# A change to a kernel

A Trainium2 kernel in raw Bass. Each change is traced through the code before it is run; then its result is given, and at the end why.

## The inputs

From the reference program:

~~~python
kernel_name = 'mk_decoder_preln_d1_seqx_r8_b1c0e4'
~~~

The reference program's inputs, by name, type and shape:

~~~text
x: float32 [16, 128, 256]
ctx_2048: float32 [16, 128, 256]
L0_attn_W_qkv: float32 [256, 768]
L0_attn_b_qkv: float32 [768]
L0_attn_W_out: float32 [256, 256]
L0_attn_b_out: float32 [256]
L0_xattn_Wh: float32 [2, 128, 128]
L0_xattn_wg_w: float32 [256, 256]
L0_xattn_wo_w: float32 [256, 256]
L0_xattn_gn_gamma: float32 [256]
L0_xattn_gn_beta: float32 [256]
L0_ffn_W_up: float32 [256, 256]
L0_ffn_W_down: float32 [256, 256]
L0_ffn_W_gate: float32 [8, 256]
L0_ffn_W_expert: float32 [256, 256]
~~~

## The kernel

This version passes the check below. Parts that the changes do not touch are left out, as marked.

~~~python
from contextlib import ExitStack
import concourse.bass as bass
from concourse import mybir
ALU = mybir.AluOpType
ACT = mybir.ActivationFunctionType
F32 = mybir.dt.float32
F32R = mybir.dt.float32r
BF16 = mybir.dt.bfloat16
AX_X = mybir.AxisListType.X
P = 128
LN_EPS = 1e-5
GN_EPS = 1e-3
# ... lines 13 to 16 left out
def kernel_body(nc, x, ctx_in, first_in, w_qkv, const_in, weights_in, mask_in, out):
    B, S, D = x.shape
    KT = D // P
    TPC = 2
    NC = B // TPC
    TOK = TPC * P
# ... lines 23 to 26 left out
    NU = P // ROWS
# ... lines 28 to 34 left out
    with ExitStack() as ctx:
        def sb(name, shape, dt=F32):
            return ctx.enter_context(nc.sbuf_tensor(name, shape, dt))
        def pb(name):
            return ctx.enter_context(nc.psum_tensor(name, [P, 512], F32))
        def sem(name):
            return ctx.enter_context(nc.semaphore(name))
        def pair(name, shape):
            return sb(name + "_hi", shape, F32R), sb(name + "_lo", shape, F32R)
        x_all = sb("x_all", [P, NC, TPC * D])
        v_all = sb("v_all", [P, NC, KT, TOK])
        wT_all = sb("wT_all", [P, KT, NC, TOK])
        v_early = [sb(f"v_early{n}", [P, KT, TOK]) for n in range(3)]
        first_sb = sb("first_sb", [P, P + 2 * KT + P // DH])
        parity = sb("parity", [P, 2])
        wqkv_raw = sb("wqkv_raw", [P, KT, 3 * D])
        wqkv = pair("wqkv", [P, KT, 3 * D])
        const_sb = sb("const_sb", list(const_in.shape))
        w_raw = sb("w_raw", [P, 2 * W2 + STEPS * PART])
        wag = pair("wag", [P, 2, KT, D])
# ... lines 55 to 60 stand in the diff
            sb(n, [P, TPC]) for n in ("minus_half", "minus_one", "ln_eps", "gn_eps"))
        hn = sb("hn", [P, TPC, D])
        hT = pair("hT", [P, KT, TOK])
        kT = sb("kT", [P, KT, TOK])
        qT = sb("qT", [P, KT, TOK])
        k_two = sb("k_two", [P, KT, 2, TOK])
        v_tok = sb("v_tok", [P, 2, TPC, PAIRS, VW])
        bv_two = sb("bv_two", [P, TPC * D])
        v_pairs = sb("v_pairs", [P, TPC, NW, 2, PAIRS, VW])
# ... lines 70 to 74 left out
        attT = pair("attT", [P, KT, TOK])
        x1n = sb("x1n", [P, TPC, D])
        x1nT_sets = [pair(f"x1nT{n}", [P, KT, TOK]) for n in range(4)]
        qpT = sb("qpT", [P, KT, TOK])
        bn1, bn2 = (sb(f"bn{n}", [P, TPC, 6]) for n in (1, 2))
        mv1, mv2 = (sb(f"mv{n}", [P, TPC, 2]) for n in (1, 2))
        rs1, rs2 = (sb(f"rs{n}", [P, TPC]) for n in (1, 2))
        neg1 = sb("neg1", [P, TPC])
        ve1, ve2 = (sb(f"ve{n}", [P, TPC]) for n in (1, 2))
        def norm_set(m):
            return tuple(sb(f"{n}{m}", [P, TPC, w] if w else [P, TPC]) for n, w in
# ... lines 86 to 96 stand in the diff
        ldiff, esec, eden, einv, rw = (
            [sb(f"{m}{n}", [P, TPC]) for n in range(2)] for m in ("ldiff", "esec", "eden", "einv", "rw"))
        def third_of(buffer, n, r):
            return buffer[:, :, :].rearrange("p a b -> p (a b)")[:, n * 2 * D:(n + 1) * 2 * D].rearrange(
                "p (a b) -> p a b", a=r)
        def sixth_of(n, r):
            return w_raw[:, n * 2 * D:(n + 1) * 2 * D].rearrange("p (a b) -> p a b", a=r)
        on = sixth_of(0, TPC), sixth_of(1, TPC)
        yT = sixth_of(2, KT), sixth_of(3, KT)
        z_full = sixth_of(4, KT), sixth_of(5, KT)
        x2n = third_of(wqkv_raw, 0, TPC), third_of(wqkv_raw, 1, TPC)
        moe = third_of(wqkv_raw, 2, TPC)
        zT = ((third_of(wqkv[0], 0, KT), third_of(wqkv[0], 1, KT)),
              (third_of(wqkv[0], 2, KT), third_of(wqkv[1], 0, KT)))
# ... lines 111 to 116 stand in the diff
            elif c == NC - 2:
                parts = hT
# ... lines 119 to 124 stand in the diff
        bv_sb = const_sb[:, 0:D]
        bout_sb = const_sb[:, D:2 * D]
        decay = const_sb[:, 2 * D:2 * D + KT * P]
        wh_sb = const_sb[:, 3 * D:4 * D].rearrange("p (h e) -> p h e", h=KT)
        whT_sb = const_sb[:, 4 * D:5 * D].rearrange("p (h e) -> p h e", h=KT)
        gb_sb = const_sb[:, 5 * D:5 * D + 2 * KT]
        mask_sel = mask_sb[:, 0:P]
        mask = mask_sb[:, P:P + WINDOW]
        def part_of(packed, first, width):
            return tuple(p.rearrange("p a b -> p (a b)")[:, first:first + KT * width]
                         .rearrange("p (k n) -> p k n", k=KT) for p in (packed[0][:, :, :], packed[1][:, :, :]))
        wout = tuple(p[:, 0] for p in wag)
        wg = tuple(p[:, 1] for p in wag)
# ... lines 138 to 141 left out
        u_bank = [pb(f"u_bank{n}") for n in range(NU)]
        o_bank = pb("o_bank")
        g_bank = [pb("g_bank0"), pb("g_bank1")]
        c_bank = pb("c_bank")
        ld_x0, ld_x1, ld_x2, ld_x, ld_ctx0, ld_ctx, ld_first, ld_wk, ld_wq, ld_wv, ld_mask, ld_const, ld_wag, ld_w = map(
            sem, "ld_x0 ld_x1 ld_x2 ld_x ld_ctx0 ld_ctx ld_first ld_wk ld_wq ld_wv ld_mask ld_const ld_wag ld_w".split())
        zeros_set, small_set, pool_const, first_keys, parity_set, bv_twice = map(
            sem, "zeros_set small_set pool_const first_keys parity_set bv_twice".split())
        wqkv_hi, wqkv_lo, wag_hi, wag_lo, later_hi, later_lo = map(
            sem, "wqkv_hi wqkv_lo wag_hi wag_lo later_hi later_lo".split())
        gram_ps, gram_sb_done, gram_hi, gram_lo = map(sem, "gram_ps gram_sb_done gram_hi gram_lo".split())
# ... lines 153 to 160 stand in the diff
        max_sb, sub_sb, exp_sb, pT_sb, rsum_sb, att_sb = map(sem, "max_sb sub_sb exp_sb pT_sb rsum_sb att_sb".split())
        kh_dma, vh_dma = map(sem, "kh_dma vh_dma".split())
        ag1, pe1, ps1, nm1, hn_sb, xb_sb = map(sem, "ag1 pe1 ps1 nm1 hn_sb xb_sb".split())
        ag2, pe2, ps2, x1n_sb = map(sem, "ag2 pe2 ps2 x1n_sb".split())
# ... lines 165 to 171 stand in the diff
        x2nT_hi, x2nT_lo, uT_hi, uT_lo = map(sem, "x2nT_hi x2nT_lo uT_hi uT_lo".split())
        top_sb, ld_sb, es_sb, ed_sb, ei_sb, rw_sb, moe_sb, dn_sb, out_sb = map(
            sem, "top_sb ld_sb es_sb ed_sb ei_sb rw_sb moe_sb dn_sb out_sb".split())
        em_sb, last_sb, st_out = map(sem, "em_sb last_sb st_out".split())
        mask_ps, mask_full_sb, mask_laid = map(sem, "mask_ps mask_full_sb mask_laid".split())
        out_dram = out.rearrange("(c t) s d -> s c t d", t=TPC)
        x_dram = x.rearrange("(c t) s d -> s c t d", t=TPC)
        def tiles(ap):
            return ap.rearrange("p (t d) -> p t d", t=TPC)
        def halves(bank, n=512):
            return bank[:, 0:n].rearrange("p (k n) -> p k n", k=KT)
        def gate(engine, c, k, done):
            engine.tensor_tensor(z_full[c % 2][:, k, :], yT[c % 2][:, k, :], wT_all[:, k, c, :],
                                 ALU.mult).then_inc(done, 1)
# ... lines 186 to 192 stand in the diff
        block = ctx.enter_context(nc.Block())
        @block.sync
        def _(sp):
            sp.dma_start(tiles(x_all[:, 0, :]), x_dram[:, 0]).then_inc(ld_x0, 16)
            w_dram = w_qkv.rearrange("(k p) n -> p k n", p=P)
            def load_wqkv(m, landed):
                at = slice(m * D, (m + 1) * D)
                sp.dma_start(wqkv_raw[:, :, at], w_dram[:, :, at]).then_inc(landed, 16)
            load_wqkv(1, ld_wk)
# ... lines 202 to 207 left out
            sp.dma_start(v_all[:, 0:3, :, :], ctx_in.rearrange("c p k n -> p c k n")[:, 0:3]).then_inc(ld_ctx0, 16)
            sp.dma_start(x_all[:, 3:NC, :].rearrange("p c (t d) -> p c t d", t=TPC), x_dram[:, 3:NC]).then_inc(ld_x, 16)
            def spread_keys(c):
                sp.wait_ge(k_sb, c + 1)
# ... lines 212 to 215 left out
            def spread_values(c):
                sp.wait_ge(vt_sb, c + 1)
# ... lines 218 to 228 left out
            sp.dma_start(v_all[:, 3:NC, :, :], ctx_in.rearrange("c p k n -> p c k n")[:, 3:NC]).then_inc(ld_ctx, 16)
# ... lines 230 to 244 left out
        def _(pool):
# ... lines 246 to 256 left out
            def norm1(c):
# ... lines 258 to 260 left out
                pool.tensor_tensor(neg1[:, :], mv1[:, :, 0], minus_one[:, :], ALU.mult).then_inc(nm1, 1)
# ... lines 262 to 264 left out
                for t in range(TPC):
                    pool.tensor_scalar(hn[:, t, :], x_all[:, c, t * D:(t + 1) * D], neg1[:, t:t + 1], rs1[:, t:t + 1],
                                       ALU.add, ALU.mult).then_inc(hn_sb, 1)
# ... lines 268 to 272 left out
            def split_later(s):
# ... lines 274 to 277 left out
                pool.tensor_tensor(later[1][:, s, :], raw, later[0][:, s, :].bitcast(F32),
                                   ALU.subtract).then_inc(later_lo, 1)
# ... lines 280 to 287 left out
            def split_wag(m):
# ... lines 289 to 291 left out
                pool.tensor_tensor(wag[1][:, m], raw, wag[0][:, m].bitcast(F32), ALU.subtract).then_inc(wag_lo, 1)
# ... lines 293 to 296 left out
            def attention(i):
# ... lines 298 to 302 left out
                if i == 0:
                    pool.wait_ge(gram_sb_done, 1)
                    pool.tensor_copy(gram[0][:, :, :], gram_sb[:, :, :]).then_inc(gram_hi, 1)
                    pool.wait_ge(gram_hi, 1)
                    pool.tensor_tensor(gram[1][:, :, :], gram_sb[:, :, :], gram[0][:, :, :].bitcast(F32),
                                       ALU.subtract).then_inc(gram_lo, 1)
# ... lines 309 to 315 left out
            def norm2(c):
                rsqrt(c, mv2, ve2, rs2, ag2, pe2, ps2, ln_eps)
            def scale_and_shift(c, tensors, nm, pe, ps, sh, eps):
                _, mv, ve, rs, neg_mean, shift = tensors[c % 2]
                pool.tensor_tensor(ve[:, :], mv[:, :, 1], eps[:, :], ALU.add).then_inc(pe, 1)
                pool.tensor_tensor(neg_mean[:, :], mv[:, :, 0], minus_one[:, :], ALU.mult).then_inc(nm, 1)
# ... lines 322 to 325 left out
                pool.tensor_tensor(shift[:, :], neg_mean[:, :], rs[:, :], ALU.mult).then_inc(sh, 1)
# ... lines 327 to 333 left out
            norm2(6)
            norm2(7)
# ... lines 336 to 400 left out
        def _(act):
            act.dma_start(first_sb[:, :], first_in).then_inc(ld_first, 16)
            act.dma_start(mask_sb[:, :], mask_in).then_inc(ld_mask, 16)
            def copy_out(bank, dst, done):
                act.activation(dst, halves(bank), ACT.Copy).then_inc(done, 1)
            def hT_out(c, bank):
                act.wait_ge(hT_ps, c + 1)
                copy_out(bank, hT[0][:, :, :], hT_hi)
            def k_out(c, bank):
                act.wait_ge(k_ps, c + 1)
                for k in range(KT):
                    last = act.activation(kT[:, k, :], halves(bank)[:, k, :], ACT.Identity,
                                          bias=bqk_sb[:, KT + k:KT + k + 1])
                last.then_inc(k_sb, 1)
            def q_out(c, bank):
                act.wait_ge(q_ps, c + 1)
                for k in range(KT):
                    last = act.activation(qT[:, k, :], halves(bank)[:, k, :], ACT.Identity,
                                          bias=bqk_sb[:, k:k + 1])
                last.then_inc(q_sb, 1)
# ... lines 421 to 423 left out
                act.activation(p[:, :, :, :], p[:, :, :, :], ACT.Exp, scale=ATT_SCALE).then_inc(exp_sb, 1)
            def lay_mask(i, j):
                act.wait_ge(pT_sb, NU * i + j + 1)
                act.activation(u_bank[j][:, :], mask_full[:, :], ACT.Copy).then_inc(mask_laid, 1)
            def probsT_out(i, j):
                act.wait_ge(pT_ps, NU * i + j + 1)
                act.activation(probsT[j][:, :], u_bank[j][:, :], ACT.Copy).then_inc(pT_sb, 1)
            def gate_out(c, bank):
                act.activation(wT_all[:, :, c, :], halves(bank), ACT.Relu).then_inc(w_sb, 1)
# ... lines 433 to 439 stand in the diff
                probsT_out(i, 0)
                exps(i, 2)
                q_out(i + 1, g_bank[0])
                probsT_out(i, 1)
                exps(i, 3)
                probsT_out(i, 2)
                probsT_out(i, 3)
                if i + 2 < NC:
                    hT_out(i + 2, u_bank[0])
                if i == 0:
                    act.wait_ge(gram_ps, 1)
                    act.activation(gram_sb[:, :, :], halves(c_bank, KT * P), ACT.Copy).then_inc(gram_sb_done, 1)
                else:
                    act.wait_ge(x1nT_ps, i)
                    copy_out(u_bank[1], x1nT_of(i - 1)[0], x1nT_hi)
# ... lines 455 to 468 left out
                if i > IN_PASS:
                    act.wait_ge(qp_ps, i)
                    copy_out(g_bank[0], qpT[:, :, :], qp_sb)
# ... lines 472 to 474 left out
                copy_out(o_bank, attT[0][:, :, :], attT_hi)
                if gated:
                    act.wait_ge(qp_ps, i)
                    copy_out(g_bank[1], qpT[:, :, :], qp_sb)
            act.wait_ge(zeros_set, 1)
            act.activation(exp_warm[:, :], zeros[:, 0:1], ACT.Exp)
            def wqkv_part(m, landed):
                at = slice(m * D, (m + 1) * D)
                act.wait_ge(landed, 16)
                act.activation(wqkv[0][:, :, at], wqkv_raw[:, :, at], ACT.Copy).then_inc(wqkv_hi, 1)
# ... lines 485 to 487 left out
            act.activation(mask_full[:, :], c_bank[:, :], ACT.Copy).then_inc(mask_full_sb, 1)
# ... lines 489 to 493 left out
            act.wait_ge(k_sb, 1)
            act.wait_ge(parity_set, 1)
            act.activation(k_two[:, :, 1, :], kT[:, :, :], ACT.Copy, scale=parity[:, 1:2]).then_inc(first_keys, 1)
# ... lines 497 to 500 left out
            def y_out(c, k, bank):
                act.activation(yT[c % 2][:, k, :], halves(bank)[:, k, :], ACT.Identity, scale=gb_sb[:, k:k + 1],
# ... lines 503 to 512 left out
            def z_hi(c):
                act.activation(zT[c % 2][0], z_full[c % 2], ACT.Copy).then_inc(zT_hi, 1)
            def u_hi(c, bank):
                act.activation(uT[c % 2][0], halves(bank), ACT.Relu).then_inc(uT_hi, 1)
            def exp_out(c):
                act.activation(esec[c % 2][:, :], ldiff[c % 2][:, :], ACT.Exp).then_inc(es_sb, 1)
            def moe_out(c, banks):
                for t, bank in enumerate(banks):
                    act.activation(moe[:, t, :], bank[:, 0:D], ACT.Copy,
                                   scale=rw[c % 2][:, t:t + 1]).then_inc(moe_sb, 1)
            def attT_half(t, bank):
                act.wait_ge(attT_ps, NC + t)
                act.activation(attT[0][:, :, t * P:(t + 1) * P], halves(bank)[:, :, t * P:(t + 1) * P],
                               ACT.Copy).then_inc(attT_hi, 1)
            act.wait_ge(kp_ps, 1)
            copy_out(g_bank[0], kT[:, :, :], kp_sb)
            exps(NC - 1, 0)
            exps(NC - 1, 1)
            probsT_out(NC - 1, 0)
            act.wait_ge(vx_ps, 4)
# ... lines 533 to 547 stand in the diff
            act.wait_ge(w_ps, 3)
            gate_out(2, g_bank[0])
            act.wait_ge(x1nT_ps, 8)
# ... lines 551 to 558 stand in the diff
            gate_out(4, g_bank[0])
            act.wait_ge(sh3, 1)
            on_out(0, o_bank)
            act.wait_ge(w_ps, 6)
            gate_out(5, u_bank[3])
            act.wait_ge(sh3, 2)
            on_out(1, u_bank[1])
            act.wait_ge(yT_ps, 1)
            y_out(0, 0, u_bank[2])
            y_out(0, 1, u_bank[2])
# ... lines 569 to 574 stand in the diff
            act.wait_ge(yT_ps, 2)
            y_out(1, 0, u_bank[2])
            y_out(1, 1, u_bank[2])
            act.wait_ge(sh3, 4)
            on_out(3, o_bank)
            act.wait_ge(w_ps, 8)
            gate_out(7, u_bank[3])
            act.wait_ge(yT_ps, 3)
            y_out(2, 0, u_bank[2])
            y_out(2, 1, u_bank[2])
# ... lines 585 to 590 stand in the diff
            z_hi(2)
            act.wait_ge(yT_ps, 4)
            y_out(3, 0, u_bank[2])
            y_out(3, 1, u_bank[2])
            act.wait_ge(sh4, 1)
            x2n_out(0, 0, x2n0_sb)
            act.wait_ge(z1_sb, 4)
            act.wait_ge(z_ps, 2)
            z_hi(3)
            act.wait_ge(x2nT_ps, 1)
            copy_out(u_bank[3], x2nT[0][0], x2nT_hi)
# ... lines 602 to 613 left out
            copy_out(u_bank[3], x2nT[1][0], x2nT_hi)
# ... lines 615 to 619 left out
            on_out(6, c_bank)
# ... lines 621 to 627 left out
            copy_out(u_bank[3], x2nT[0][0], x2nT_hi)
# ... lines 629 to 641 left out
            copy_out(u_bank[3], x2nT[1][0], x2nT_hi)
# ... lines 643 to 647 left out
            on_out(7, o_bank)
# ... lines 649 to 663 left out
            copy_out(u_bank[3], x2nT[0][0], x2nT_hi)
# ... lines 665 to 682 left out
            copy_out(u_bank[3], x2nT[1][0], x2nT_hi)
# ... lines 684 to 690 left out
            copy_out(u_bank[3], x2nT[0][0], x2nT_hi)
# ... lines 692 to 698 left out
            copy_out(u_bank[3], x2nT[1][0], x2nT_hi)
# ... lines 700 to 706 left out
        def _(dve):
# ... lines 708 to 713 left out
            def normalize(c, src, dst, mv, rs, ps, done):
                dve.wait_ge(ps, c + 1)
                for t in range(TPC):
                    dve.tensor_scalar(dst[:, t, :], src(t), mv[:, t, 0:1], rs[:, t:t + 1],
                                      ALU.subtract, ALU.mult).then_inc(done, 1)
            def x_tile(c):
                return lambda t: x_all[:, c, t * D:(t + 1) * D]
            def lo_of(bank, parts, done):
                dve.tensor_tensor(parts[1][:, :, :], halves(bank), parts[0][:, :, :].bitcast(F32),
                                  ALU.subtract).then_inc(done, 1)
            def hT_split(c, bank):
                dve.wait_ge(hT_hi, c + 1)
                lo_of(bank, hT, hT_lo)
            def soften(i, j):
# ... lines 728 to 732 left out
                dve.tensor_tensor(probs[j][:, :, :, :].rearrange("p u h k -> p (u h) k"), bank,
                                  rowmax[:, j, :].unsqueeze(2).broadcast_to([P, TPC * KT * 2, WINDOW]),
                                  ALU.subtract).then_inc(sub_sb, 1)
            def v_out(c, bank):
# ... lines 737 to 741 left out
                    dve.wait_ge(bv_twice, TPC)
                dve.tensor_tensor(v_tok[:, :, :, :, 0:DH].rearrange("p h t j d -> p h (t j) d"),
                                  bank[:, :].rearrange("p (a h d) -> p h a d", h=2, d=DH),
                                  bv_two[:, :].rearrange("p (a h d) -> p h a d", h=2, d=DH),
                                  ALU.add).then_inc(vt_sb, 1)
            def att_out(i, t, bank):
                o = bank[:, 0:HEADS * VW].rearrange("p (h v) -> p h v", v=VW)
                dve.reciprocal(rsum[:, t, :], o[:, :, DH]).then_inc(rsum_sb, 1)
                dve.wait_ge(rsum_sb, TPC * i + t + 1)
# ... lines 751 to 756 stand in the diff
                norm_stats(x_tile(c), bn1, mv1, ag1)
            def norm2(c):
                normalize(c, x_tile(c), x1n, mv2, rs2, ps2, x1n_sb)
            def norm2_stats(c):
                dve.wait_ge(x1_sb, c + 1)
                norm_stats(x_tile(c), bn2, mv2, ag2)
            def add_attention(c, bank):
                dve.wait_ge(y_ps, c + 1)
                dve.wait_ge(xb_sb, TPC * (c + 1))
                dve.tensor_tensor(x_all[:, c, :], bank[:, :], x_all[:, c, :], ALU.add).then_inc(x1_sb, 1)
            def attention(i):
                for j in range(3):
                    soften(i, j)
                if i == 0:
                    dve.wait_ge(ld_x2, 16)
                    norm1_stats(2)
                else:
                    add_attention(i - 1, g_bank[1])
                    norm2_stats(i - 1)
                soften(i, 3)
# ... lines 777 to 782 stand in the diff
                    dve.wait_ge(x1nT_hi, i)
                    lo_of(u_bank[1], x1nT_of(i - 1), x1nT_lo)
                for t in range(TPC):
                    dve.wait_ge(pv_ps, TPC * i + t + 1)
                    att_out(i, t, O_BANKS[t])
                if i == 0:
                    dve.wait_ge(ld_x, 16)
                if i + 3 < NC:
                    norm1_stats(i + 3)
                dve.wait_ge(attT_hi, i + 1)
                lo_of(o_bank, attT, attT_lo)
            def norm1(c):
                normalize(c, x_tile(c), hn, mv1, rs1, ps1, hn_sb)
            def wqkv_part(n, m, landed):
# ... lines 797 to 799 left out
                dve.tensor_tensor(wqkv[1][:, :, at], wqkv_raw[:, :, at], wqkv[0][:, :, at].bitcast(F32),
                                  ALU.subtract).then_inc(wqkv_lo, 1)
# ... lines 802 to 815 left out
            dve.wait_ge(k_sb, 1)
            dve.wait_ge(parity_set, 1)
            dve.tensor_scalar(k_two[:, :, 0, :], kT[:, :, :], parity[:, 0:1], None, ALU.mult).then_inc(first_keys, 1)
            dve.wait_ge(ld_const, 16)
            v_out(0, o_bank)
# ... lines 821 to 829 left out
            def x2n_out(c, t, done):
                mv, rs = norm_x2[c % 2][1], norm_x2[c % 2][3]
                dve.tensor_scalar(x2n[c % 2][:, t, :], x_all[:, c, t * D:(t + 1) * D], mv[:, t, 0:1], rs[:, t:t + 1],
                                  ALU.subtract, ALU.mult).then_inc(done, 1)
            def u_lo(c, bank):
                dve.scalar_tensor_tensor(out=uT[c % 2][1], in0=halves(bank), scalar=0.0, in1=uT[c % 2][0].bitcast(F32),
                                         op0=ALU.max, op1=ALU.subtract).then_inc(uT_lo, 1)
            def route(c, banks):
# ... lines 838 to 840 left out
                dve.tensor_tensor(ldiff[c % 2][:, :], top[c % 2][:, :, 1], top[c % 2][:, :, 0],
                                  ALU.subtract).then_inc(ld_sb, 1)
            def weigh(c):
# ... lines 844 to 848 left out
                for t in range(TPC):
                    last = dve.scalar_tensor_tensor(out=rw[c % 2][:, t:t + 1], in0=es[:, t:t + 1],
                                                    scalar=inv[:, t:t + 1], in1=inv[:, t:t + 1],
                                                    op0=ALU.mult, op1=ALU.add)
                last.then_inc(rw_sb, 1)
            def add_down(c, bank):
                dve.tensor_tensor(x_all[:, c, :], bank[:, :], x_all[:, c, :], ALU.add).then_inc(dn_sb, 1)
            def add_experts(c, banks):
                for t, bank in enumerate(banks):
                    xt = x_all[:, c, t * D:(t + 1) * D]
                    last = dve.scalar_tensor_tensor(out=xt, in0=bank[:, 0:D], scalar=rw[c % 2][:, t:t + 1], in1=xt,
                                                    op0=ALU.mult, op1=ALU.add)
                last.then_inc(em_sb, 1)
# ... lines 862 to 869 stand in the diff
                dve.tensor_tensor(attT[1][:, :, at], halves(bank)[:, :, at], attT[0][:, :, at].bitcast(F32),
                                  ALU.subtract).then_inc(attT_lo, 1)
            def add_half(t, bank):
                xt = x_all[:, NC - 1, t * D:(t + 1) * D]
                dve.wait_ge(y_ps, NC + t)
                dve.wait_ge(xb_sb, TPC * NC)
                dve.tensor_tensor(xt, bank[:, 0:D], xt, ALU.add).then_inc(x1_sb, 1)
            def stats_half(t):
                dve.wait_ge(x1_sb, NC + t)
                dve.bn_stats(bn2[:, t, :], x_all[:, NC - 1, t * D:(t + 1) * D])
            soften(NC - 1, 0)
            soften(NC - 1, 1)
            soften(NC - 1, 2)
# ... lines 883 to 895 stand in the diff
            dve.wait_ge(x1nT_hi, 7)
            lo_of(u_bank[2], x1nT_of(6), x1nT_lo)
            attT_lo_half(1, u_bank[0])
            add_half(0, o_bank)
            stats_half(0)
            add_half(1, g_bank[1])
            stats_half(1)
# ... lines 903 to 919 stand in the diff
            o_stats(1, u_bank[1])
            dve.wait_ge(o_ps, 3)
            dve.wait_ge(on_sb, 2)
            o_stats(2, c_bank)
            dve.wait_ge(yT_sb, 1)
            dve.wait_ge(w_sb, 1)
            gate(dve, 0, 0, z0d_sb)
            dve.wait_ge(yT_sb, 2)
            gate(dve, 0, 1, z1_sb)
            dve.wait_ge(o_ps, 4)
            o_stats(3, o_bank)
            dve.wait_ge(zT_hi, 1)
            z_lo(dve, 0, zTd_lo)
            dve.wait_ge(o_ps, 5)
# ... lines 934 to 936 left out
            dve.wait_ge(w_sb, 2)
# ... lines 938 to 946 left out
            dve.wait_ge(o_ps, 6)
# ... lines 948 to 967 left out
            o_stats(6, c_bank)
# ... lines 969 to 985 left out
            add_down(0, c_bank)
# ... lines 987 to 995 left out
            add_down(1, c_bank)
# ... lines 997 to 999 left out
            o_stats(7, o_bank)
# ... lines 1001 to 1018 left out
            add_down(2, c_bank)
# ... lines 1020 to 1031 left out
            add_down(3, c_bank)
# ... lines 1033 to 1046 left out
            add_down(4, c_bank)
# ... lines 1048 to 1062 left out
            add_down(5, c_bank)
# ... lines 1064 to 1085 left out
            add_down(6, o_bank)
            dve.wait_ge(em_sb, 2)
            for t, bank in enumerate((c_bank, u_bank[3])):
# ... lines 1089 to 1091 left out
        def _(pe):
            def turn(bank, src, done):
                for k in range(KT):
                    for t in range(TPC):
                        last = pe.matmul(bank[:, k * TOK + t * P:k * TOK + t * P + P],
                                         src[:, t, k * P:(k + 1) * P], ident, start=(k == t == 0), stop=True,
                                         is_transpose=True, skip_group_check=True)
                last.then_inc(done, 1)
            def features(bank, w, col, srcT, done, lo=None, of=range(KT)):
                for wn, sn in ((0, 0), (1, 0), (0, 1)):
                    if sn == 1 and lo is not None:
                        pe.wait_ge(*lo)
                    for f in of:
                        for k in range(KT):
                            last = pe.matmul(bank[:, f * TOK:(f + 1) * TOK],
                                             w[wn][:, k, col + f * P:col + (f + 1) * P], srcT[sn][:, k, :],
                                             start=(f == wn == sn == k == 0), stop=(sn == 1 and k == KT - 1),
                                             skip_group_check=True)
                if f == KT - 1:
                    last.then_inc(done, 1)
            def tokens(banks, srcT, w, width, col, done, lo=None, of=range(TPC)):
                for sn, wn in ((0, 0), (0, 1), (1, 0)):
                    if sn == 1 and lo is not None:
                        pe.wait_ge(*lo)
                    for t in of:
                        bank, at = banks[t]
                        for k in range(KT):
                            last = pe.matmul(bank[:, at:at + width], srcT[sn][:, k, t * P:(t + 1) * P],
                                             w[wn][:, k, col:col + width], start=(at == sn == wn == k == 0),
                                             stop=(sn == 1 and k == KT - 1), skip_group_check=True)
# ... lines 1122 to 1124 left out
            def mask_product(bank):
                return pe.matmul(bank[:, :], mask_sel, mask.unsqueeze(1).broadcast_to([P, 512 // WINDOW, WINDOW]),
                                 start=True, stop=False, skip_group_check=True)
            def scores(i):
# ... lines 1129 to 1133 left out
                pe.wait_ge(q_sb, i + 1)
                for t in range(TPC):
                    for k in range(KT):
                        for j in range(NU):
                            rows = slice(ROWS * j, ROWS * (j + 1))
                            for w in range(NW):
                                at = t * P + w * WINDOW
                                last = pe.matmul(
                                    u_bank[j][WINDOW * w:WINDOW * (w + 1), (t * KT + k) * P:(t * KT + k + 1) * P],
                                    qT[rows, k, at:at + WINDOW], k_two[rows, k, :, at:at + WINDOW],
                                    start=False, stop=True, skip_group_check=True)
                last.then_inc(s_ps, 1)
            def turn_probs(i, j):
                pe.wait_ge(exp_sb, NU * i + j + 1)
                for u in range(TPC * KT):
                    last = pe.matmul(u_bank[j][:, u * P:(u + 1) * P],
                                     probs[j][:, u, :, :].rearrange("p h k -> p (h k)"), ident,
                                     start=(u == 0), stop=True, is_transpose=True, skip_group_check=True)
# ... lines 1152 to 1155 left out
            def values(i, t, bank):
                for j in range(NU):
                    for k in range(KT):
                        pair = k * NU + j
                        for w in range(NW):
                            at = (t * KT + k) * P + WINDOW * w
                            last = pe.matmul(
                                bank[WINDOW * w:WINDOW * (w + 1), pair * 2 * VW:(pair + 1) * 2 * VW],
                                probsT[j][:, at:at + WINDOW], v_pairs[:, t, w, :, pair, :],
                                start=True, stop=True)
                last.then_inc(pv_ps, 1)
            def attention_turn(bank, i=NC - 1):
                for t in range(TPC):
                    pe.wait_ge(att_sb, TPC * i + t + 1)
                    for k in range(KT):
                        mm = pe.transpose(bank[:, k * TOK + t * P:k * TOK + t * P + P],
                                          att[:, t, k * P:(k + 1) * P], ident)
                mm.then_inc(attT_ps, 1)
            def attention_half(t, bank):
                pe.wait_ge(att_sb, TPC * (NC - 1) + t + 1)
                for k in range(KT):
                    mm = pe.transpose(bank[:, k * TOK + t * P:k * TOK + t * P + P], att[:, t, k * P:(k + 1) * P], ident)
                mm.then_inc(attT_ps, 1)
            def cross_queries(c, bank, lo=None):
                srcT = x1nT_of(c)
                for gn, xn in ((0, 0), (1, 0), (0, 1)):
                    if xn == 1 and lo is not None:
                        pe.wait_ge(*lo)
                    for h in range(KT):
                        last = pe.matmul(bank[:, h * TOK:(h + 1) * TOK], gram[gn][:, h, :], srcT[xn][:, h, :],
                                         start=(gn == xn == h == 0), stop=(xn == 1), skip_group_check=True)
                last.then_inc(qp_ps, 1)
            def cross_keys(bank):
                for h in range(KT):
                    last = pe.matmul(bank[:, h * TOK:(h + 1) * TOK], gram_sb[:, h, :], v_all[:, NC - 1, h, :],
                                     start=True, stop=True)
                last.then_inc(kp_ps, 1)
            def cross_products(c, left, right):
                for t in range(TPC):
                    for h in range(KT):
                        last = pe.matmul(c_bank[:, h * P:(h + 1) * P], left[:, h, t * P:(t + 1) * P],
                                         right[:, h, t * P:(t + 1) * P], start=(c == t == h == 0), stop=True,
                                         skip_group_check=True)
                last.then_inc(sc_ps, 1)
            def cross_scores(c):
                pe.wait_ge(qp_sb, c + 1)
                if c == 0:
                    pe.wait_ge(gram_sb_done, 1)
                if c == 3:
                    pe.wait_ge(ld_ctx, 16)
                cross_products(c, v_all[:, c], qpT)
            def last_cross_scores():
                cross_products(NC - 1, kT, x1nT_full)
            def cross_values(c, bank):
                for h in range(KT):
                    for t in range(TPC):
# ... lines 1212 to 1222 stand in the diff
                    pe.matmul(bank[:, 0:KT * P], zeros[:, 0:P], zeros[:, 0:KT * P], start=True, stop=True,
# ... lines 1224 to 1231 stand in the diff
                if 1 < i <= IN_PASS + 1:
                    pe.wait_ge(w_sb, i - 1)
                features(g_bank[0], wqkv, D, hT, k_ps, (hT_lo, i + 2))
                if i == 0:
                    pe.wait_ge(ld_const, 16)
                    pe.wait_ge(mask_full_sb, 1)
                    for h in range(KT):
                        mm = pe.matmul(c_bank[:, h * P:(h + 1) * P], whT_sb[:, h, :], whT_sb[:, h, :],
                                       start=True, stop=True)
                    mm.then_inc(gram_ps, 1)
                if i > 0:
                    pe.wait_ge(wag_lo, 1)
                    pe.wait_ge(attT_hi, i)
                    if i > 1:
                        pe.wait_ge(qp_sb, i - 1)
                    tokens(both(g_bank[1]), attT, wout, D, 0, y_ps, (attT_lo, i))
                turn_probs(i, 0)
                pe.wait_ge(k_sb, i + 2)
                features(g_bank[0], wqkv, 0, hT, q_ps)
                turn_probs(i, 1)
                if i > 0:
                    pe.wait_ge(x1_sb, i)
                tokens(both(g_bank[1]), hT, wqkv, D, 2 * D, v_ps)
                if i < 2:
                    pe.wait_ge(q_sb, i + 2)
                    if i == 0:
# ... lines 1258 to 1263 stand in the diff
                    pe.wait_ge(pT_sb, NU * i + 1)
                    turn(u_bank[0], hn, hT_ps)
                if i > 0:
                    pe.wait_ge(pT_sb, NU * i + 2)
                    pe.wait_ge(x1n_sb, TPC * i)
                    turn(u_bank[1], x1n, x1nT_ps)
                values_wait(i)
                values(i, 0, O_BANKS[0])
                pe.wait_ge(vt_sb, i + 2)
                values(i, 1, O_BANKS[1])
                gated = 0 < i <= IN_PASS
                if i == 1:
                    pe.wait_ge(va_sb, 3)
                if i == 0:
                    pe.wait_ge(va_sb, 1)
                    cross_values(1, g_bank[0])
                if gated:
                    pe.wait_ge(wag_lo, 2)
                    pe.wait_ge(q_sb, i + 2)
                    pe.wait_ge(x1nT_hi, i)
                    features(g_bank[0], wg, 0, x1nT_of(i - 1), w_ps, (x1nT_lo, i))
                if i > IN_PASS:
                    pe.wait_ge(q_sb, i + 2)
                    pe.wait_ge(x1nT_hi, i)
                    cross_queries(i - 1, g_bank[0], (x1nT_lo, i))
                attention_turn(o_bank, i)
# ... lines 1290 to 1296 left out
            mask_product(c_bank).then_inc(mask_ps, 1)
# ... lines 1298 to 1301 left out
            turn(g_bank[0], hn, hT_ps)
            stay_awake(FILL, o_bank)
            pe.wait_ge(wqkv_hi, 1)
            pe.wait_ge(wqkv_lo, 1)
            pe.wait_ge(hT_hi, 1)
            features(g_bank[1], wqkv, D, hT, k_ps, (hT_lo, 1))
            pe.wait_ge(wqkv_lo, 2)
            features(g_bank[0], wqkv, 0, hT, q_ps)
            pe.wait_ge(wqkv_lo, 3)
            tokens(both(o_bank), hT, wqkv, D, 2 * D, v_ps)
            pe.wait_ge(hn_sb, 2 * TPC)
            pe.wait_ge(k_sb, 1)
            turn(g_bank[1], hn, hT_ps)
# ... lines 1315 to 1317 left out
            pe.wait_ge(qp_sb, 6)
            cross_keys(g_bank[0])
            pe.wait_ge(attT_hi, 7)
            tokens(both(g_bank[1]), attT, wout, D, 0, y_ps, (attT_lo, 7))
            turn_probs(NC - 1, 0)
            cross_values(3, o_bank)
            turn_probs(NC - 1, 1)
            pe.wait_ge(kp_sb, 1)
            cross_values(4, g_bank[0])
            cross_scores(5)
            turn_probs(NC - 1, 2)
            turn_probs(NC - 1, 3)
            pe.wait_ge(va_sb, 4)
            cross_values(7, o_bank)
            pe.wait_ge(pT_sb, 32)
            pe.wait_ge(vh_dma, 16 * 2 * NW * NC)
# ... lines 1334 to 1346 stand in the diff
            tokens([(o_bank, 0), (g_bank[1], 0)], attT, wout, D, 0, y_ps, (attT_lo, 9), of=(1,))
            pe.wait_ge(x1nT_hi, 7)
            cross_queries(6, u_bank[1], (x1nT_lo, 7))
            features(g_bank[0], wg, 0, x1nT_of(2), w_ps)
# ... lines 1351 to 1368 stand in the diff
            turn(u_bank[2], on[0], yT_ps)
            cross_out(3, o_bank)
            pe.wait_ge(w_sb, 4)
            features(u_bank[0], wg, 0, x1nT_of(6), w_ps)
            pe.wait_ge(yT_sb, 2)
            turn(u_bank[2], on[1], yT_ps)
            pe.wait_ge(w_sb, 5)
            cross_out(4, g_bank[0])
            pe.wait_ge(zT_hi, 1)
            pe.wait_ge(later_lo, STEPS)
            pe.wait_ge(x1_sb, 9)
            tokens(both(g_bank[1]), zT[0], wo, D, 0, z_ps, (zTd_lo, 1))
            pe.wait_ge(w_sb, 6)
# ... lines 1382 to 1386 left out
            cross_out(6, c_bank)
            pe.wait_ge(yT_sb, 6)
            turn(u_bank[2], on[1], yT_ps)
            cross_out(7, o_bank)
# ... lines 1391 to 1413 left out
            tokens(both(c_bank), uT[0], wdn, D, 0, dn_ps, (uT_lo, 1))
# ... lines 1415 to 1419 left out
            tokens(both(c_bank), uT[1], wdn, D, 0, dn_ps, (uT_lo, 2))
# ... lines 1421 to 1432 left out
            tokens(both(c_bank), uT[0], wdn, D, 0, dn_ps, (uT_lo, 3))
# ... lines 1434 to 1440 left out
            tokens(both(c_bank), uT[1], wdn, D, 0, dn_ps, (uT_lo, 4))
# ... lines 1442 to 1448 left out
            tokens(both(c_bank), uT[0], wdn, D, 0, dn_ps, (uT_lo, 5))
# ... lines 1450 to 1457 left out
            tokens(both(c_bank), uT[1], wdn, D, 0, dn_ps, (uT_lo, 6))
# ... lines 1459 to 1469 left out
            tokens(both(o_bank), uT[0], wdn, D, 0, dn_ps)
            pe.wait_ge(dn_sb, 6)
            pe.wait_ge(uT_hi, 8)
            for t in range(TPC):
                tokens([(c_bank, 0), (u_bank[3], 0)], uT[1], wdn, D, 0, dn_ps, (uT_lo, 8), of=(t,))
def kernel(**inputs):
# ... lines 1476 to 1496 left out
    decay = (dm / np.sqrt(np.float32(hd))).transpose(2, 0, 1).reshape(P, -1).astype(np.float32)
# ... lines 1498 to 1505 left out
    arrays = {
# ... lines 1507 to 1511 left out
        "const": np.concatenate([
            rows(b_qkv[2 * d:]), rows(a["L0_attn_b_out"]), decay,
# ... lines 1514 to 1529 left out
~~~

## The check

Each version is built for the chip and then run in the instruction-level simulator with its race detector on. The run must end, and the outputs must be finite and agree with the reference within bounds. A version can fail by a data race, a semaphore race, a deadlock, NaN or inf, wrong values, a read of memory that it has not written, or a refusal by the build. The simulator fills memory that was never written with NaN and refuses most reads of bytes that still belong to an earlier tile.

## Change 1, to the kernel above

~~~diff
--- before.py
+++ after.py
@@ -55,6 +55,7 @@
         later = pair("later", [P, STEPS, PART])
         gram_sb = sb("gram_sb", [P, KT, P])
         gram = pair("gram", [P, KT, P])
+        aT = gram
         mask_sb = sb("mask_sb", [P, P + WINDOW], BF16)
         zeros = sb("zeros", [P, 2 * P], BF16)
         minus_half, minus_one, ln_eps, gn_eps = (
@@ -86,11 +87,9 @@
                          (("bn", 6), ("mv", 2), ("ve", 0), ("rs", 0), ("neg_mean", 0), ("shift", 0)))
         norm_o = norm_set("_o0"), norm_set("_o1")
         norm_x2 = norm_set("_x0"), norm_set("_x1")
-        dec = sb("dec", [P, KT * P])
-        dabs = sb("dabs", [P, KT * P])
         exp_warm = sb("exp_warm", [P, 1])
         mask_full = sb("mask_full", [P, 512])
-        aT = sb("aT", [P, KT, P])
+        v_split = [pair(f"v_split{n}", [P, KT, TOK]) for n in range(3)]
         x1nT_last = pair("x1nT_last", [P, KT, TOK])
         x2nT_0 = pair("x2nT_0", [P, KT, TOK])
         top = [sb(f"top{n}", [P, TPC, 8]) for n in range(2)]
@@ -111,6 +110,13 @@
         uT = (third_of(wqkv[1], 1, KT), third_of(wqkv[1], 2, KT)), (attT[0][:, :, :], attT[1][:, :, :])
         x2nT = tuple((a[:, :, :], b[:, :, :]) for a, b in (x2nT_0, x1nT_sets[0]))
         x1nT_full = qT[:, :, :]
+        def v_pair(c):
+            if c < 3:
+                return v_split[c][0][:, :, :], v_split[c][1][:, :, :]
+            if c < 6:
+                hi, lo = ((0, 1), (2, 3), (4, 5))[c - 3]
+                return third_of(wqkv[hi // 3], hi % 3, KT), third_of(wqkv[lo // 3], lo % 3, KT)
+            return wout if c == 6 else (x2nT_0[0][:, :, :], x2nT_0[1][:, :, :])
         def x1nT_of(c):
             if c == NC - 1:
                 parts = x1nT_last
@@ -119,6 +125,7 @@
             else:
                 parts = x1nT_sets[max(0, c - IN_PASS)]
             return parts[0][:, :, :], parts[1][:, :, :]
+        dec, dabs = hn[:, 0, :], hn[:, 1, :]
         ident = first_sb[:, 0:P]
         bqk_sb = first_sb[:, P:P + 2 * KT]
         block_rows = first_sb[:, P + 2 * KT:P + 2 * KT + P // DH]
@@ -153,8 +160,8 @@
         hT_ps, k_ps, q_ps, v_ps, attT_ps, y_ps = map(sem, "hT_ps k_ps q_ps v_ps attT_ps y_ps".split())
         x1nT_ps, w_ps, qp_ps, vx_ps, sc_ps = map(sem, "x1nT_ps w_ps qp_ps vx_ps sc_ps".split())
         s_ps, pT_ps, pv_ps = map(sem, "s_ps pT_ps pv_ps".split())
-        k_sb, q_sb, vt_sb, x1_sb, w_sb, qp_sb, va_sb, vd_sb = map(
-            sem, "k_sb q_sb vt_sb x1_sb w_sb qp_sb va_sb vd_sb".split())
+        k_sb, q_sb, vt_sb, x1_sb, w_sb, qp_sb, va_sb = map(
+            sem, "k_sb q_sb vt_sb x1_sb w_sb qp_sb va_sb".split())
         kp_ps, kp_sb, xf_sb = map(sem, "kp_ps kp_sb xf_sb".split())
         hT_hi, hT_lo, attT_hi, attT_lo, x1nT_hi, x1nT_lo = map(
             sem, "hT_hi hT_lo attT_hi attT_lo x1nT_hi x1nT_lo".split())
@@ -165,7 +172,8 @@
         ag3, nm3, pe3, ps3, sh3, on_sb = map(sem, "ag3 nm3 pe3 ps3 sh3 on_sb".split())
         ag4, nm4, pe4, ps4, sh4, x2n0_sb, x2nd_sb, x2na_sb = map(
             sem, "ag4 nm4 pe4 ps4 sh4 x2n0_sb x2nd_sb x2na_sb".split())
-        dec_sb, abs_sb, aT_sb = map(sem, "dec_sb abs_sb aT_sb".split())
+        dec_sb, abs_sb, aT_hi, aT_lo = map(sem, "dec_sb abs_sb aT_hi aT_lo".split())
+        vs_hi, vs_lo = map(sem, "vs_hi vs_lo".split())
         o_ps, yT_ps, z_ps, x2nT_ps, up_ps, ex_ps, dn_ps = map(sem, "o_ps yT_ps z_ps x2nT_ps up_ps ex_ps dn_ps".split())
         yT_sb, z0p_sb, z0d_sb, z1_sb, zT_hi, zTd_lo, zTp_lo, x2_sb = map(
             sem, "yT_sb z0p_sb z0d_sb z1_sb zT_hi zTd_lo zTp_lo x2_sb".split())
@@ -186,7 +194,8 @@
         def z_lo(engine, c, done):
             engine.tensor_tensor(zT[c % 2][1], z_full[c % 2], zT[c % 2][0].bitcast(F32),
                                  ALU.subtract).then_inc(done, 1)
-        VALUE_ORDER = (0, 1, 2, 3, 4, 5, 7, 6)
+        VALUE_ORDER = (0, 1, 2, 3, 4, 7, 5, 6)
+        SPLIT_ORDER = (0, 1, 2, 4, 7, 5, 3, 6)
         O_BANKS = (o_bank, g_bank[1])
         WAKE = 21
         FILL = 5
@@ -433,7 +442,16 @@
             def early_values(c, bank):
                 act.wait_ge(vx_ps, c + 1)
                 copy_out(bank, v_early[c][:, :, :], va_sb)
+            def whole_hi(c, copied):
+                act.wait_ge(va_sb, copied)
+                whole = v_early[c][:, :, :] if c < len(v_early) else v_all[:, c, :, :]
+                act.activation(v_pair(c)[0], whole, ACT.Copy).then_inc(vs_hi, 1)
+            def bank_hi(c, bank):
+                act.wait_ge(vx_ps, VALUE_ORDER.index(c) + 1)
+                act.activation(v_pair(c)[0], halves(bank), ACT.Copy).then_inc(vs_hi, 1)
             def attention(i):
+                if 2 <= i < 2 + len(v_early):
+                    whole_hi(i - 2, i - 1)
                 exps(i, 0)
                 k_out(i + 1, g_bank[0])
                 exps(i, 1)
@@ -533,15 +551,17 @@
             copy_out(o_bank, v_all[:, 3, :, :], va_sb)
             exps(NC - 1, 2)
             probsT_out(NC - 1, 1)
+            bank_hi(4, g_bank[0])
             exps(NC - 1, 3)
             probsT_out(NC - 1, 2)
             probsT_out(NC - 1, 3)
+            bank_hi(7, o_bank)
             attT_half(0, g_bank[0])
             act.wait_ge(x1nT_ps, 7)
             copy_out(u_bank[2], x1nT_of(6)[0], x1nT_hi)
             attT_half(1, u_bank[0])
-            act.wait_ge(vx_ps, 7)
-            copy_out(u_bank[3], v_all[:, 5, :, :], va_sb)
+            bank_hi(5, u_bank[3])
+            whole_hi(3, 4)
             act.wait_ge(qp_ps, 7)
             act.wait_ge(sc_ps, 6)
             copy_out(u_bank[1], qpT[:, :, :], qp_sb)
@@ -551,8 +571,8 @@
             copy_out(u_bank[2], x1nT_full, xf_sb)
             act.wait_ge(xf_sb, 1)
             act.activation(x1nT_of(7)[0], x1nT_full, ACT.Copy).then_inc(x1nT_hi, 1)
-            act.wait_ge(vx_ps, 8)
-            copy_out(u_bank[3], v_all[:, 6, :, :], va_sb)
+            act.wait_ge(y_ps, 9)
+            bank_hi(6, u_bank[3])
             act.wait_ge(w_ps, 4)
             gate_out(3, u_bank[0])
             act.wait_ge(w_ps, 5)
@@ -569,6 +589,7 @@
             act.wait_ge(w_ps, 7)
             gate_out(6, u_bank[0])
             act.wait_ge(z1_sb, 1)
+            act.wait_ge(o_ps, 4)
             z_hi(0)
             act.wait_ge(sh3, 3)
             on_out(2, c_bank)
@@ -585,6 +606,7 @@
             act.wait_ge(sh3, 5)
             on_out(4, g_bank[0])
             act.wait_ge(z1_sb, 2)
+            act.wait_ge(o_ps, 5)
             z_hi(1)
             act.wait_ge(z1_sb, 3)
             act.wait_ge(z0p_sb, 1)
@@ -751,6 +773,10 @@
                 dve.tensor_tensor(att[:, t, :].rearrange("p (h d) -> p h d", d=DH), o[:, :, 0:DH],
                                   rsum[:, t, :].unsqueeze(2).broadcast_to([P, HEADS, DH]),
                                   ALU.mult).then_inc(att_sb, 1)
+            def values_lo(c, whole):
+                hi, lo = v_pair(c)
+                dve.wait_ge(vs_hi, SPLIT_ORDER.index(c) + 1)
+                dve.tensor_tensor(lo, whole, hi.bitcast(F32), ALU.subtract).then_inc(vs_lo, 1)
             def norm1_stats(c):
                 if c == 0:
                     dve.wait_ge(ld_x0, 16)
@@ -777,6 +803,8 @@
                 if i > 0:
                     norm2(i - 1)
                 v_out(i + 1, g_bank[1])
+                if 2 <= i < 2 + len(v_early):
+                    values_lo(i - 2, v_early[i - 2][:, :, :])
                 if i + 2 < NC:
                     hT_split(i + 2, u_bank[0])
                 if i > 0:
@@ -862,8 +890,6 @@
             def add_last_down(t, bank):
                 xt = x_all[:, NC - 1, t * D:(t + 1) * D]
                 dve.tensor_tensor(xt, bank[:, 0:D], xt, ALU.add).then_inc(last_sb, 1)
-            def values_out(c, bank):
-                dve.tensor_copy(v_all[:, c, :, :], halves(bank)).then_inc(vd_sb, 1)
             def attT_lo_half(t, bank):
                 at = slice(t * P, (t + 1) * P)
                 dve.wait_ge(attT_hi, NC + t)
@@ -883,13 +909,11 @@
             soften(NC - 1, 3)
             add_attention(6, g_bank[1])
             norm2_stats(6)
-            dve.wait_ge(vx_ps, 5)
-            values_out(4, g_bank[0])
-            dve.wait_ge(vx_ps, 6)
-            values_out(7, o_bank)
+            values_lo(4, halves(g_bank[0]))
+            norm2(6)
             dve.wait_ge(pv_ps, 15)
             att_out(NC - 1, 0, u_bank[1])
-            norm2(6)
+            values_lo(7, halves(o_bank))
             dve.wait_ge(pv_ps, 16)
             att_out(NC - 1, 1, g_bank[1])
             attT_lo_half(0, g_bank[0])
@@ -903,17 +927,23 @@
             dve.drain()
             for t in range(TPC):
                 dve.bn_aggr(mv2[:, t, :], bn2[:, t, :]).then_inc(ag2, 1)
+            values_lo(5, halves(u_bank[3]))
             norm2(7)
+            values_lo(3, v_all[:, 3, :, :])
             dve.wait_ge(x1nT_hi, 8)
             dve.tensor_tensor(x1nT_of(7)[1], x1nT_full, x1nT_of(7)[0].bitcast(F32), ALU.subtract).then_inc(x1nT_lo, 1)
             dve.wait_ge(sc_ps, 8)
-            dve.tensor_tensor(dec[:, :], c_bank[:, 0:KT * P], decay, ALU.mult).then_inc(dec_sb, 1)
+            dve.tensor_tensor(dec, c_bank[:, 0:KT * P], decay, ALU.mult).then_inc(dec_sb, 1)
             dve.wait_ge(dec_sb, 1)
-            dve.scalar_tensor_tensor(out=dabs[:, :], in0=dec[:, :], scalar=-1.0, in1=dec[:, :],
+            dve.scalar_tensor_tensor(out=dabs, in0=dec, scalar=-1.0, in1=dec,
                                      op0=ALU.mult, op1=ALU.max).then_inc(abs_sb, 1)
             dve.wait_ge(abs_sb, 1)
-            dve.tensor_scalar(aT[:, :, :].rearrange("p k n -> p (k n)"), dabs[:, :], 1.0, None,
-                              ALU.max).then_inc(aT_sb, 1)
+            flat_aT = tuple(a[:, :, :].rearrange("p k n -> p (k n)") for a in aT)
+            dve.tensor_scalar(flat_aT[0], dabs, 1.0, None, ALU.max).then_inc(aT_hi, 1)
+            dve.wait_ge(aT_hi, 1)
+            dve.scalar_tensor_tensor(out=flat_aT[1], in0=dabs, scalar=1.0, in1=flat_aT[0].bitcast(F32),
+                                     op0=ALU.max, op1=ALU.subtract).then_inc(aT_lo, 1)
+            values_lo(6, halves(u_bank[3]))
             dve.wait_ge(o_ps, 1)
             o_stats(0, o_bank)
             dve.wait_ge(o_ps, 2)
@@ -1212,11 +1242,18 @@
                         last = pe.matmul(bank[:, h * TOK + t * P:h * TOK + (t + 1) * P],
                                          v_all[:, c, h, t * P:(t + 1) * P], wh_sb[:, h, :], start=True, stop=True)
                 last.then_inc(vx_ps, 1)
+            def split_lo(c):
+                pe.wait_ge(vs_lo, SPLIT_ORDER.index(c) + 1)
             def cross_out(c, bank):
-                v = v_early[c][:, :, :] if c < len(v_early) else v_all[:, c]
-                for h in range(KT):
-                    mm = pe.matmul(bank[:, :].rearrange("p (t h e) -> p t h e", t=TPC, h=KT)[:, :, h, :],
-                                   aT[:, h, :], v[:, h, :], start=True, stop=True)
+                v = v_pair(c)
+                split_lo(c)
+                for an, vn in ((0, 0), (0, 1), (1, 0)):
+                    if c == 0 and an == 1:
+                        pe.wait_ge(aT_lo, 1)
+                    for h in range(KT):
+                        mm = pe.matmul(bank[:, :].rearrange("p (t h e) -> p t h e", t=TPC, h=KT)[:, :, h, :],
+                                       aT[an][:, h, :], v[vn][:, h, :], start=(an == vn == h == 0), stop=(an == 1),
+                                       skip_group_check=True)
                 mm.then_inc(o_ps, 1)
             def stay_awake(products, bank=c_bank):
                 for _ in range(products):
@@ -1224,8 +1261,6 @@
                               skip_group_check=True)
             def attention(i):
                 scores(i)
-                if i > 1:
-                    cross_scores(i - 2)
                 pe.wait_ge(hT_hi, i + 2)
                 if i == 1:
                     pe.wait_ge(va_sb, 2)
@@ -1258,6 +1293,8 @@
                         pe.wait_ge(ld_ctx0, 16)
                     cross_values(2 * i, g_bank[0])
                 turn_probs(i, 2)
+                if i > 1:
+                    cross_scores(i - 2)
                 turn_probs(i, 3)
                 if i + 2 < NC:
                     pe.wait_ge(hn_sb, TPC * (i + 3))
@@ -1334,13 +1371,13 @@
             values(NC - 1, 0, u_bank[1])
             pe.wait_ge(x1_sb, 7)
             values(NC - 1, 1, g_bank[1])
-            pe.wait_ge(vd_sb, 1)
+            split_lo(4)
             attention_half(0, g_bank[0])
             pe.wait_ge(x1n_sb, 14)
             turn(u_bank[2], x1n, x1nT_ps)
             cross_values(5, u_bank[3])
             attention_half(1, u_bank[0])
-            pe.wait_ge(vd_sb, 2)
+            split_lo(7)
             pe.wait_ge(attT_hi, 8)
             tokens([(o_bank, 0)], attT, wout, D, 0, y_ps, (attT_lo, 8), of=(0,))
             pe.wait_ge(attT_hi, 9)
@@ -1351,18 +1388,18 @@
             cross_scores(6)
             pe.wait_ge(x1n_sb, 16)
             turn(u_bank[2], x1n, x1nT_ps)
-            pe.wait_ge(va_sb, 5)
+            split_lo(5)
             cross_values(6, u_bank[3])
             pe.wait_ge(xf_sb, 1)
             last_cross_scores()
             features(u_bank[0], wg, 0, x1nT_of(3), w_ps)
-            pe.wait_ge(aT_sb, 1)
+            pe.wait_ge(aT_hi, 1)
             pe.wait_ge(x1_sb, 8)
             cross_out(0, o_bank)
             cross_out(1, u_bank[1])
             pe.wait_ge(w_sb, 3)
             features(g_bank[0], wg, 0, x1nT_of(4), w_ps)
-            pe.wait_ge(va_sb, 6)
+            split_lo(6)
             features(u_bank[3], wg, 0, x1nT_of(5), w_ps)
             cross_out(2, c_bank)
             pe.wait_ge(on_sb, 2)
~~~

### Trace

1. Hunks in order.
- `aT = gram` makes `aT` an F32R hi/lo pair.
- `dec`, `dabs` and the old `aT` are dropped; `v_split` adds three pairs of [P, KT, TOK].
- `v_pair(c)` maps chunks 0-2 to `v_split`, 3-5 to thirds of `wqkv`, 6 to `wout`, 7 to `x2nT_0`.
- `dec, dabs` become slices of `hn`.
- Semaphores: `vd_sb` and `aT_sb` go; `aT_hi`, `aT_lo`, `vs_hi`, `vs_lo` come.
- `VALUE_ORDER` changes; `SPLIT_ORDER` is new.
- ACT: `whole_hi`, `bank_hi`, and the waits on `y_ps` 9 and `o_ps` 4 and 5.
- DVE: `values_lo`, a moved `norm2(6)`, and the `aT` split.
- PE: `split_lo`, a three-product `cross_out`, and `cross_scores(i - 2)` moved behind `turn_probs(i, 2)`.

2. Space. TOK = 256 and KT = 2, so one [P, KT, TOK] F32 buffer is 2048 bytes. Growth is 6 x 2048 = 12288 bytes less 3 x 1024 = 3072, so 9216 bytes per partition. The Trainium skill (SBUF) gives about 208 KiB usable. The sizes of `later`, `w_raw`, `probs` and others rest on lines left out, so the total cannot be formed. This stays a residual risk.

3. Do the `vs_hi` counts match? ACT runs `whole_hi` for 0, 1, 2 in attention(2), (3), (4), then `bank_hi(4)`, `bank_hi(7)`, `bank_hi(5)`, `whole_hi(3, 4)`, `bank_hi(6)`. That is `SPLIT_ORDER` (0,1,2,4,7,5,3,6), values 1 to 8. DVE issues `values_lo` for 0, 1, 2, 4, 7, 5, 3, 6, the same sequence, so `vs_lo` counts match too. One engine increments each semaphore.

4. Do the `vx_ps` counts match? PE issues cross_values 0 and 1 in attention(0), 2 in attention(1), then 3, 4, 7, 5, 6. The new `VALUE_ORDER` gives 4→5, 7→6, 5→7, 6→8, as issued.

5. Chunks 0-2. `whole_hi(0, 1)` waits `va_sb` 1 and reads `v_early[0]`. `whole_hi(2, 3)` waits 3, and attention(1) on PE already needs `va_sb` 3. DVE reads `v_early` after `vs_hi`, which carries that order. The `v_split` buffers have no other user.

6. Is `wqkv` free when chunks 4, 3 and 5 land in it? Its last PE reads are the q and v products of attention(6). `bank_hi(4)` waits `vx_ps` 5, from `cross_values(4, g_bank[0])`, issued after attention(6). The Trainium skill (TensorE) states that MATMULs start and complete in program order, so those reads are finished. Chunks 5 and 3 come later on ACT, and each lo write follows `vs_hi`. Flat thirds are 512 elements; chunk 3 uses thirds 0 and 1 of `wqkv[0]`, chunk 4 third 2 of `wqkv[0]` and third 0 of `wqkv[1]`, chunk 5 thirds 1 and 2 of `wqkv[1]`. They do not overlap.

7. The same bytes are `zT[0]` (chunk 3), `zT[1]` (chunk 4) and `uT[0]` (chunk 5). `z_hi(0)` waits `o_ps` 4, the end of `cross_out(3, o_bank)`; `z_hi(1)` waits `o_ps` 5. Can the first wait deadlock, since `on_out(2, c_bank)` stands behind it on ACT? PE runs `turn(u_bank[2], on[0], yT_ps)` for chunk 0, then `cross_out(3, o_bank)`, then the features giving `w_ps` 7. ACT has already waited `w_ps` 7 for `gate_out(6, u_bank[0])`, so `o_ps` 4 is already met. For `z_hi(1)`, the wait `sh3` 5 already depends on the chunk 4 output. `uT[0]` is written after `cross_out(7)`, because its up product follows the x2nT turn.

8. Chunk 6 goes into `wout`. Its last reader is the `of=(1,)` product, `y_ps` 9, and ACT waits `y_ps` 9 before `bank_hi(6, u_bank[3])`. The lo half follows by `vs_hi` 8. `p[:, 0]` is [P, KT, D], equal to [P, 2, 256].

9. Chunk 7 goes into `x2nT_0`, later filled by `copy_out(u_bank[3], x2nT[0][0], x2nT_hi)` after `x2nT_ps` 1. ACT produces `x2n_out(0, 0, x2n0_sb)` only after `yT_ps` 4. PE issues `turn(u_bank[2], on[1], yT_ps)` for chunk 3 and directly `cross_out(7, o_bank)`. The x2n turn therefore follows `cross_out(7)`, and its semaphore covers the read.

10. PSUM reuse. `split_lo(4)` (vs_lo 4) precedes `attention_half(0, g_bank[0])`. `split_lo(7)` (5) precedes tokens into `o_bank`. `split_lo(5)` (6) precedes `cross_values(6, u_bank[3])`. `split_lo(6)` (8) precedes `features(u_bank[3], ...)`. In each, the ACT read ends before the DVE read by `vs_hi`, so the two engines do not meet in a bank. Each DVE subtract has one PSUM input, as the Trainium skill (PSUM) demands.

11. A cycle around the tail? DVE `values_lo(5)` needs ACT `bank_hi(5)`, which follows `attT_half(1, u_bank[0])` and needs PE only to `cross_values(5)` and attention_half(1). These need `att_sb` 16, produced before on DVE. PE then waits `x1n_sb` 16 from `norm2(7)`, after `values_lo(5)`, with nothing behind it. `values_lo(3)` needs `vs_hi` 7, before ACT's `qp_ps` 7 wait. `values_lo(6)` needs `vx_ps` 8 and `y_ps` 9, both ahead of PE's `aT_hi` wait. No cycle shows.

12. The moved `norm2(6)` overwrites `x1n`. The turn of chunk 5 sits in attention(6). `values_lo(4)` before it waits `vs_hi` 4, hence `vx_ps` 5, which is later on PE. It also needs `ps2` 7 from pool; the pool lines before its `norm2(6)` are partly left out.

13. `aT` over `gram`: the last `gram` reader is `cross_queries(6, u_bank[1], ...)`, before `last_cross_scores()`, which gives `sc_ps` 8. DVE waits `sc_ps` 8. `cross_keys` reads `gram_sb`, untouched. `hn` is last turned in attention(5) for chunk 7; the same wait covers it. `dec`, `dabs` and `aT_hi` are each waited for before the next read. `hn[:, 0, :]` is [P, 256] = [P, KT * P].

14. `cross_out`: order (0,0), (0,1), (1,0) sums hi·hi, hi·lo and lo·hi. `start` only on the first product clears the bank's bits; h = 1 then overwrites its own columns and later products add. By the Trainium skill (PSUM), one `first_mm` with disjoint columns is the valid idiom. PE waits `aT_hi`, and `aT_lo` in chunk 0 before an = 1. Both operands are F32R, and the residual lo·lo is tiny.

15. Moved `cross_scores(i - 2)`: for i = 2..6 it uses `qpT` of chunk i-2. The next `qpT` overwrite waits `qp_ps` i. For i > IN_PASS, cross_queries(i - 1) stands later on PE. In the gated case that product is in left-out lines, but ACT copies it after `attT` of the same trip. The `c_bank` start at c = 0 still follows `gram_sb_done`.

16. Weighing: every new alias has a closing wait. The riskiest access is the overwrite of chunk 3's pair by `z_hi(0)`, closed by `act.wait_ge(o_ps, 4)`. Residual doubt lies in the SBUF total and in left-out pool lines. The forecast is a pass.

Verdict before the run: it passes the check (chance of passing: 80 in 100).

### Result

The version failed with a data race.

~~~text
PsumBankConflict: PSUM bank conflict (core 0): PE WRITE(g_bank0) and the earlier Activation READ(g_bank0) both use PSUM bank 5, partitions 0-31, and nothing orders them: the earlier instruction is Activation instruction #99 and engine PE is only synchronized with Activation instructions through #98.
Prior Instruction I-731 : ACT Activation wait:S[qp_ps]>=3 out=[dt.float32@qpT_set:[[512, 128], [1, 512]]] in=[dt.float32@g_bank0_set:[[512, 128], [1, 512]], 0, 1, 0] func=ActivationFunctionType.Copy  update:S[qp_sb]++1
Current Instruction I-2651 :  PE Matmult wait:S[hT_hi]>=6 out=[dt.float32@g_bank0_set:[[512, 128], [1, 256]]] in=[dt.float32r@hT_hi_set:[[512, 128], [1, 256]], dt.float32r@wqkv_hi_set+256:[[1536, 128], [1, 128]]] start_tensor_calc=True stop_tensor_calc=False tile_size=(128, 128) tile_position=(0, 0) 
~~~

## Trying a fix

PE WRITE of `g_bank0` is not ordered after Activation #99, the copy of `g_bank0` to `qpT` with `qp_ps` >= 3. That copy belongs to ACT's `attention(3)`. The PE matmul waits `hT_hi` >= 6 and uses the key columns from `D`, so it is the first k product of `attention(4)`. Before the change, `cross_scores(2)` stood at the head of `attention(4)` and its `pe.wait_ge(qp_sb, c + 1)` reached 3, which covered #99. Moving `cross_scores(i - 2)` behind `turn_probs(i, 2)` puts that wait after the write. The same gap opens in trips 5 and 6. A repair can supply `qp_sb` >= `i - 1` before `features(g_bank[0], ...)` once `i > IN_PASS + 1`; trips 2 and 3 already wait for `w_sb` there. A wait alone keeps the moved scores in place.

~~~diff
--- before.py
+++ after.py
@@ -1267,4 +1267,6 @@
                 if 1 < i <= IN_PASS + 1:
                     pe.wait_ge(w_sb, i - 1)
+                if i > IN_PASS + 1:
+                    pe.wait_ge(qp_sb, i - 1)
                 features(g_bank[0], wqkv, D, hT, k_ps, (hT_lo, i + 2))
                 if i == 0:
~~~

PE now waits for the third, fourth and fifth `qpT` copies before it restarts `g_bank[0]` in trips 4, 5 and 6. Those are the counts the unmoved scores waited for at nearly the same point, so no new cycle is expected. In the earlier gated trips the copy comes from `g_bank[1]`, whose own `qp_sb` wait precedes its next write. The remaining risk is a second fault in the new value splits, hidden until now, or in left-out lines. Chance of passing: 86 in 100.

The patched version passed the check.

The pass confirms that the `qp_sb` wait before the key product closes the race and that no further fault shows in the check; the patched version was not run on a chip. This is a cure. The moved scores and the value splits stay. The key product of trips 4 to 6 gives up its freedom to start before the previous trip's `qpT` copy ends, as that bank's reuse demands.

## Why change 1 failed

The deciding rule is bank reuse: a new TensorE write must be ordered after the other engine's last read of that bank. Before the change, the wait inside `cross_scores(i - 2)` did this as a side effect. The Trainium skill (PSUM) says that a TensorE write and a ScalarE read on one bank and quadrant at once raise `PSUM_COLLISION`, and that colliding reads mostly return wrong data. Whether the two overlap in time on a chip was not run.

The trace in hindsight. Step 15 went wrong. It treated the moved `cross_scores(i - 2)` only as a reader of `qpT` and writer of `c_bank`. It never asked which PE instructions had relied on its wait `pe.wait_ge(qp_sb, c + 1)`. Step 10, on PSUM reuse, covered only the tail banks.

IN_PASS can be recovered as 2 from the printed code: the tail gates chunks 2 to 7 itself, leaving chunks 0 and 1 for the gated trips. Trip 4 is thus the first to follow a `qpT` copy out of `g_bank[0]`, and `1 < i <= IN_PASS + 1` leaves it out. The existing `pe.wait_ge(qp_sb, i - 1)` before the `y_ps` product stands after the key product, too late. Step 16's claim that every new alias had a closing wait did not touch this bank, which is reused without being a new alias.

To carry over. When a call that contains a semaphore wait is moved later on an engine, list every instruction it now stands behind. Where the moved wait ordered one of those instructions after a conflicting access on another engine or by a DMA, in a PSUM bank or in SBUF, check that something else still orders the two.
